# A change to a kernel

A Trainium2 kernel in raw Bass. Each change is traced through the code before it is run; then its result is given, and at the end why.

## The inputs

The reference program's inputs, by name, type and shape:

~~~text
L0_attn_x: float32 [8, 256, 128]
L0_attn_Wq: float32 [512, 128]
L0_attn_Wk: float32 [512, 128]
L0_attn_Wv: float32 [1024, 128]
L0_attn_Wg: float32 [1024, 128]
L0_attn_Wo: float32 [128, 1024]
L0_attn_gn_weight: float32 [1024]
L0_attn_gn_bias: float32 [1024]
L0_ffn_ln1_g: float32 [128]
L0_ffn_ln1_b: float32 [128]
L0_ffn_w_qkv: float32 [128, 384]
L0_ffn_b_qkv: float32 [384]
L0_ffn_w_o: float32 [128, 128]
L0_ffn_b_o: float32 [128]
L0_ffn_ln2_g: float32 [128]
L0_ffn_ln2_b: float32 [128]
L0_ffn_gate_w: float32 [128, 8]
L0_ffn_gate_b: float32 [8]
L0_ffn_W1: float32 [8, 128, 512]
L0_ffn_b1: float32 [8, 512]
L0_ffn_W2: float32 [8, 512, 128]
L0_ffn_b2: float32 [8, 128]
~~~

## The kernel

This version passes the check below. Parts that the changes do not touch are left out, as marked.

~~~python
from contextlib import ExitStack
import numpy as np
import concourse.bass as bass
from concourse import mybir
F32 = mybir.dt.float32
F32R = mybir.dt.float32r
U32 = mybir.dt.uint32
ALU = mybir.AluOpType
ACT = mybir.ActivationFunctionType
AX = mybir.AxisListType
P = 128
SEQ = 256
D = 128
CT = 4
CH = CT * P
CB = CH // SEQ
EPS = 1e-5
HA, DK = 16, 8
VW = 16
# ... lines 20 to 26 stand in the diff
KNOWN = (2, 3, 4)
XRING = 16
PAGE0 = tuple(sum(PAGES[:i]) for i in range(len(PAGES) + 1))
# ... lines 30 to 32 left out
GNW, GNB, G1, L1B, G2, L2B, BV, BQK, BAUG = 0, 8, 16, 17, 18, 19, 20, 21, 23
class Signal:
    def __init__(self, sem, per):
        self.sem, self.per = sem, per
    def __call__(self, n, k):
        return n * self.per + k
def constants(NT):
# ... lines 40 to 47 left out
    for h in range(HR):
        rel = np.arange(P)[None, :] - s
        diag = np.where(rel >= 0, gamma[h] ** np.maximum(rel, 0), 0.0)
# ... lines 51 to 54 left out
    below = np.arange(E)[None, :] < np.arange(E)[:, None]
    page_of = TT * np.arange(E)
    thr = P * (page_of[:, None] + np.arange(TT)[None, :])
    route = np.concatenate([np.arange(E), page_of, thr.reshape(-1), below.reshape(-1), np.arange(max(PAGES))]).astype(np.float32)
    copies = NT * P * np.arange(2)
# ... lines 60 to 71 stand in the diff
        return v.reshape(-1, GA, 4, DK).transpose(0, 2, 3, 1).reshape(-1, P)
    def tiles(v):
        return v.reshape(-1, P, v.shape[1]).transpose(2, 0, 1)
    aug = np.zeros((P, 2), np.float32)
    aug[AUG::32, 1] = 1.0
    qkv, bias = w["L0_ffn_w_qkv"], w["L0_ffn_b_qkv"]
    qk = np.concatenate([w["L0_attn_Wq"], w["L0_attn_Wk"]], 0)
    gn = [w["L0_attn_gn_" + k].reshape(HR, P).T for k in ("weight", "bias")]
# ... lines 80 to 90 left out
def build(nc, a, out):
    x_d = a["L0_attn_x"]
    NTOK = x_d.shape[0] * x_d.shape[1]
    NT = NTOK // P
    NCH = NTOK // CH
    ctx = ExitStack()
    scope = [ctx]
    with ctx:
        def sb(name, shape, dt=F32):
            return scope[0].enter_context(nc.sbuf_tensor(name, shape, dt))
        def sg(name, per):
            return Signal(ctx.enter_context(nc.semaphore(name)), per)
# ... lines 103 to 109 left out
        vec = sb("vec", [P, 25])
# ... lines 111 to 115 left out
        tok = sb("tok", [P, 2, 2, NT], U32)
# ... lines 117 to 122 left out
        vaug = sb("vaug", [P, 2, CT * HA * VW + VW])
# ... lines 124 to 132 left out
        sel = picked.enter_context(nc.sbuf_tensor("sel", [P, 2, 2, GA, P], F32R))
# ... lines 134 to 148 left out
        before = sb("before", [1, E, E])
# ... lines 150 to 172 left out
        ffn_only = ExitStack()
        scope[0] = ffn_only
        scope[0] = tiles_only = ExitStack()
        hTe = sb("hTe", [P, 2, P])
# ... lines 177 to 184 stand in the diff
        hT = sb("hT", [P, CH])
        hi = sb("hi", [P, 2, CH], F32R)
        low = sb("low", [P, 2, CH], F32R)
        qm = sb("qm", [P, 2, SEQ], F32R)
# ... lines 189 to 195 left out
        xn = sb("xn", [P, 2, CT, D])
# ... lines 197 to 219 left out
        qkr = (qr0, qr1), (kr0, kr1)
        turn = sg1[:].rearrange("p (b h) t -> p b h t", b=2)
# ... lines 222 to 228 stand in the diff
        rw_high = sg("rw_high", 0)
        rw_low = sg("rw_low", 0)
        bob = sg("bob", 0)
        weighted = sg("weighted", 0)
# ... lines 233 to 242 stand in the diff
        scattered = [sg("scattered%d" % i, 16 * 2 * CT) for i in range(2)]
        xl = [sg("xl%d" % i, 0) for i in range(XRING)]
        xo = [sg("xo%d" % i, 0) for i in range(8)]
        gathered = [sg("gat%d" % i, 16) for i in range(8)]
        r = {k: sg("r_" + k, v) for k, v in dict(
            stat=8, rstd=CB, z=4, chain_z=CB).items()}
        r.update({k: sg("r_" + k, v) for k, v in dict(
            zTp=1, zh=1, zl=1, qkp=4, qk=4, swap_q=64, swap_k=64, swap_sin=4, cos=4, rot=4, vp=4, vr=4, gp=4, sgT=4, scp=8, sc=8, op=8, ost=16, omv=16,
            chain=8, ors=8, oh=16, ohTp=8, on=8, yT=8, wop=1, x_done=1).items()})
        swapped = r["swap_q"], r["swap_k"]
        stored = ctx.enter_context(nc.semaphore("stored"))
        passed = ctx.enter_context(nc.semaphore("passed"))
# ... lines 255 to 270 left out
        def opens(n):
            return n % NCH == 0
# ... lines 273 to 316 left out
        OTHERS = CT - 1
        SCATTER_AT = 3
# ... lines 319 to 325 stand in the diff
        OPENED = {8: HT, 9: Q, 10: K, 11: V}
        STRIP_AT, SCORES_AT = 12, 16
# ... lines 328 to 333 stand in the diff
        SIN, ADD = (15, 16, 17, 18), (19, 20, 21, 22)
        PLAN = (((0,), (1,)), ((2,), (3,)), ((4,), (5,)), ((6,), (SIN[0],)),
# ... lines 336 to 367 left out
        class SpMoe:
            @staticmethod
            def load(e, rnd, t):
# ... lines 371 to 379 left out
                e.dma_start(xt[:, k % XRING, :].bitcast(U32), xs_d[bass.ds(page * P, P), :]).then_inc(xl[k % XRING].sem, 16)
            @staticmethod
            def experts(e, rnd):
# ... lines 383 to 389 stand in the diff
            def outputs_stored(e, rnd):
                for q in range(8):
# ... lines 392 to 414 left out
                    for gap in range(2):
                        planned(e, SpRet, c, u, gap, before, after)
# ... lines 417 to 422 stand in the diff
            for dst, src in (
                (ident[:], a["c_ident"]), (vec[:], a["vec"]), (wqk[:], a["wqk"]), (wv[:], a["wv"]), (wo[:], a["L0_ffn_w_o"]), (bo_bc[:], a["L0_ffn_b_o"].partition_broadcast(P)),
            ):
                e.dma_start(dst, src).then_inc(ld["w"], 16)
            e.dma_start(x_sb[:, CT:, :], x_tok[:, CT:, :]).then_inc(ld["x"], 16)
            for dst, src in (
                (route[:], a["c_route"]), (gate_w[:], a["L0_ffn_gate_w"]), (gb_bc[:], a["L0_ffn_gate_b"].partition_broadcast(P)),
# ... lines 430 to 441 stand in the diff
                SpMoe.gather(e, 0, c)
# ... lines 443 to 449 stand in the diff
                SpMoe.gather(e, 1, c)
            for c in range(NCH):
# ... lines 452 to 454 left out
        class PoolFfn:
            @staticmethod
            def selections(e, rnd):
                e.memset(sel[:].bitcast(F32), 0.0).then_inc(picks.sem, 1)
# ... lines 459 to 465 stand in the diff
                e.wait_ge(f["stat"].sem, f["stat"](n, 8))
                e.sem_inc(passed)
                e.tensor_scalar(ln_t[:, 1, :], mv[:, b, :, 1], 1.0 + EPS, EPS * EPS, ALU.mult, ALU.add).then_inc(f["chain"].sem, 1)
                e.wait_ge(f["chain"].sem, f["chain"](n, 1))
                e.sem_inc(passed)
                e.tensor_tensor(r12[:, b, :], ln_t[:, 1, :], mhalf[:], ALU.pow).then_inc(f["rstd"].sem, 1)
                e.tensor_scalar(ln_t[:, 0, :], mv[:, b, :, 1], 1.0, EPS, ALU.mult, ALU.add).then_inc(f["chain"].sem, 1)
                e.wait_ge(f["chain"].sem, f["chain"](n, 2))
                e.sem_inc(passed)
                e.tensor_tensor(r1[:, b, :], ln_t[:, 0, :], mhalf[:], ALU.pow).then_inc(f["rstd_x"].sem, 1)
            @staticmethod
            def rstd(e, n):
                e.wait_ge(f["stat2"].sem, f["stat2"](n, 8))
                e.sem_inc(passed)
                e.tensor_scalar(ln_t[:, 5, :], mv2[:, :, 1], 1.0, EPS, ALU.mult, ALU.add).then_inc(f["chain2"].sem, 1)
# ... lines 481 to 484 left out
            def head(e, n):
                if n == 0:
                    e.wait_ge(ld["w"], 16 * NLD_W)
# ... lines 488 to 492 left out
            def steps(e, n):
# ... lines 494 to 498 left out
                e.wait_ge(f["stat"].sem, f["stat"](n, 8))
                e.wait_ge(f["rstd_x"].sem, f["rstd_x"](n, 1))
                if n >= 2:
                    e.wait_ge(f["x1"].sem, f["x1"](n - 2, 1))
                for t in range(CT):
                    e.tensor_scalar(xn[:, b, t, :], x_part(n % NCH, t), mv[:, b, t, 0:1], r1[:, b, t:t + 1], ALU.subtract, ALU.mult).then_inc(f["xn"].sem, 1)
                e.wait_ge(f["xn"].sem, f["xn"](n, 4))
                e.sem_inc(passed)
                e.tensor_tensor(xn[:, b, :, :], xn[:, b, :, :], bo_bc[:].unsqueeze(1).broadcast_to([P, CT, D]), ALU.add).then_inc(f["xnb"].sem, 1)
# ... lines 508 to 520 left out
            def weights(e, n):
                mine = slice(CT * (n % NCH), CT * (n % NCH) + CT)
                e.wait_ge(f["ev"].sem, f["ev"](n, 1))
                e.tensor_scalar(den[:, 0, :], ev[:], 2.0, 2.0, ALU.mult, ALU.add).then_inc(f["gw"].sem, 1)
# ... lines 525 to 531 left out
                e.sem_inc(passed)
                e.tensor_tensor(gw[:, 1, mine], ev[:], gw[:, 0, mine], ALU.mult).then_inc(f["gw"].sem, 1)
        class PoolMoe:
# ... lines 535 to 541 stand in the diff
                    i, k = divmod(j, 2)
                    if half_steps:
                        c, u = half_steps
                        e.wait_ge(f["pexp"].sem, f["pexp"](c, u + at))
                    e.indirect_dma_start(xs_d, bass.IndirectOffsetOnAxis(ap=sidx[:, n % 2, k, i:i + 1], axis=0),
# ... lines 547 to 566 left out
        class PoolRet:
# ... lines 568 to 571 left out
            def norm(e, c):
                for bb in range(CB):
                    half = slice(2 * bb, 2 * bb + 2)
                    e.wait_ge(r["stat"].sem, r["stat"](c, 4 * bb + 4))
                    e.sem_inc(passed)
                    e.tensor_scalar(ln_t[:, 0, half], mv[:, 0, half, 1], 1.0, EPS, ALU.mult, ALU.add).then_inc(r["chain_z"].sem, 1)
                    e.wait_ge(r["chain_z"].sem, r["chain_z"](c, bb + 1))
                    e.sem_inc(passed)
                    e.tensor_tensor(r1[:, 0, half], ln_t[:, 0, half], mhalf[:, 0:2], ALU.pow).then_inc(r["rstd"].sem, 1)
# ... lines 581 to 584 left out
            def steps(e, c, steps, before, after):
                def group_rstd(u):
# ... lines 587 to 590 left out
                    e.tensor_scalar(ors[:, b, 0, :], omv[:, b, :, 1], 1.0, EPS, ALU.mult, ALU.add).then_inc(r["chain"].sem, 1)
# ... lines 592 to 612 left out
        def _(e):
            e.memset(mhalf[:], -0.5).then_inc(zeroed.sem, 1)
            e.memset(vaug[:], 0.0).then_inc(zeroed.sem, 1)
            e.memset(msp[:], 0.0).then_inc(zeroed.sem, 1)
            e.wait_ge(zeroed.sem, 3)
            e.memset(vaug[:, :, 0:CT * HA * VW].rearrange("p b (x w) -> p b x w", w=VW)[:, :, :, DK:DK + 1], 1.0).then_inc(zeroed.sem, 1)
# ... lines 619 to 626 left out
        class DveFfn:
            @staticmethod
            def stats(e, n):
                if n >= 2:
                    e.wait_ge(f["xn"].sem, f["xn"](n - 2, 4))
                norm_stats(e, n, lambda t: x_part(n % NCH, t), st, mv[:, n % 2, :, :], f["stat"])
            @staticmethod
            def rows(e, n):
                e.wait_ge(f["stat"].sem, f["stat"](n, 8))
                e.wait_ge(f["rstd"].sem, f["rstd"](n, 1))
# ... lines 637 to 640 left out
                DveFfn.stats(e, n)
                DveFfn.rows(e, n)
# ... lines 643 to 648 stand in the diff
            def weigh(e, n, s):
                bb, g = divmod(s, GA)
                e.wait_ge(f["oqp"].sem, f["oqp"](n, s + 1))
                o = ps[:, result_bank(n, s), SEQ:2 * SEQ].rearrange("p (q j k) -> p q j k", q=2, k=32)
                e.reciprocal(rec[:, s % 2, :, :], o[:, :, :, DK]).then_inc(f["rec"].sem, 1)
                e.wait_ge(f["rec"].sem, f["rec"](n, s + 1))
                e.tensor_tensor(o_tm[:, 2 * bb:2 * bb + 2, 32 * g:32 * g + 32].rearrange("p q (j k) -> p q j k", k=DK), o[:, :, :, 0:DK],
                                rec[:, s % 2, :, :].unsqueeze(3).broadcast_to([P, 2, 4, DK]), ALU.mult).then_inc(f["o_tm"].sem, 1)
            @staticmethod
            def biggest(e, n, s, pr):
                e.wait_ge(f["s_ps"].sem, f["s_ps"](n, 2 * s + pr + 1))
                e.tensor_reduce(msp[:, s % 2, :, 64 * pr + AUG:64 * pr + AUG + 33:32].rearrange("p q j -> p j q"),
                                ps[:, score_banks(2 * s + pr), :].rearrange("p j (q k) -> p j q k", q=2), AX.X, ALU.max, negate=True).then_inc(f["smax"].sem, 1)
            @staticmethod
            def attended(e, n):
# ... lines 664 to 666 left out
                e.wait_ge(f["xnb"].sem, f["xnb"](n, 1))
                e.tensor_tensor(x1c, ps[:, bank, :], xn[:, n % 2, :, :].rearrange("p t d -> p (t d)"), ALU.add).then_inc(f["x1"].sem, 1)
# ... lines 669 to 673 left out
            def rows2(e, n):
# ... lines 675 to 683 left out
                if n == 0:
                    e.wait_ge(ld["late"], 16 * NLD_LATE)
                c = n % NCH
                e.tensor_copy(rows[:, n % 2, :, :, D:D + 1].bitcast(U32), tok[:, n // NCH, :, CT * c:CT * c + CT].unsqueeze(3)).then_inc(f["z2"].sem, 1)
            @staticmethod
            def halved(e, n):
                xc = x_flat[:, n % NCH * CH:(n % NCH + 1) * CH]
                e.scalar_tensor_tensor(xc, x1[:].rearrange("p t d -> p (t d)"), 0.5, xc, ALU.mult, ALU.add).then_inc(f["half"].sem, 1)
            @staticmethod
            def opened(e, n, u):
# ... lines 694 to 696 left out
                    DveFfn.low_part(e, n, 1, True)
                if STRIP_AT <= u < STRIP_AT + GA:
# ... lines 699 to 706 stand in the diff
                    DveFfn.rows(e, n + 1)
            @staticmethod
            def head(e, n):
                if n:
                    return
                if n == 0:
                    e.wait_ge(ld["w"], 16 * NLD_W)
                    e.wait_ge(zeroed.sem, 4)
                    e.tensor_copy(bvb[:], vec[:, BV:BV + 1].broadcast_to([P, P])).then_inc(bob.sem, 1)
                DveFfn.low_part(e, n, 0, True)
                DveFfn.low_part(e, n, 1, True)
                if n == 0:
                    e.wait_ge(ld["x"], 16)
# ... lines 720 to 727 stand in the diff
                DveFfn.rows(e, n + 1)
                DveFfn.biggest(e, n, 0, 0)
                DveFfn.biggest(e, n, 0, 1)
            @staticmethod
            def steps(e, n):
                old = None if opens(n) else n - 1
                new = None if closes(n) else n + 1
                at = chain(n)
                for s in range(8):
                    bb, g = divmod(s, GA)
                    ahead, known = following(n, s), ranked(n, s)
                    e.wait_ge(f["mTp"].sem, f["mTp"](n, s + 1))
                    e.tensor_tensor(qm[:, s % 2, :], ps[:, 5, 0:SEQ], qp[:, n % 2, g, bb * SEQ:(bb + 1) * SEQ].bitcast(F32), ALU.add).then_inc(f["qm"].sem, 1)
# ... lines 741 to 812 left out
            def center(e, s):
                part = rw_in[:, 2 * s:2 * s + 2, :]
# ... lines 815 to 821 left out
            def split_low(e, s):
                mine = slice(2 * SPLIT[s], 2 * SPLIT[s] + 2)
                e.wait_ge(rw_high.sem, s + 1)
                low = rwl[:, mine, :] if SPLIT[s] < 8 else rwql[:, 2 * SPLIT[s] - 16:2 * SPLIT[s] - 14, :]
# ... lines 826 to 865 left out
        class DveMoe:
# ... lines 867 to 958 left out
            def last_sum(e, rnd, c):
                i, got = CT * c, got_rows(c)
                x0, rest = x_sb[:, i, :], x_sb[:, i + 1:i + CT, :]
# ... lines 962 to 1010 left out
        class DveRet:
# ... lines 1012 to 1026 left out
                    e.bn_stats(st[:, t, :], x_part(c, t)).then_inc(r["stat"].sem, 1)
                for t in two:
                    e.wait_ge(r["stat"].sem, r["stat"](c, 2 * bb + t + 1))
                    e.sem_inc(passed)
                    e.bn_aggr(mv[:, 0, t, :], st[:, t, :]).then_inc(r["stat"].sem, 1)
# ... lines 1032 to 1037 left out
                e.wait_ge(r["stat"].sem, r["stat"](c, 4 * bb + 4))
                e.wait_ge(r["rstd"].sem, r["rstd"](c, bb + 1))
# ... lines 1040 to 1042 left out
            def piece(e, s, c, bb, p):
# ... lines 1044 to 1058 left out
                if p in SIN:
                    b, i = divmod(SIN.index(p), 2)
                    part, turned = swap[:, b, 2 * i:2 * i + 2, :], qkr[b][bb][:, 2 * i:2 * i + 2, :]
# ... lines 1062 to 1064 left out
                    e.tensor_tensor(part, part, sin[:].unsqueeze(1).broadcast_to([P, 2, SEQ]), ALU.mult).then_inc(r["swap_sin"].sem, 1)
                if p in ADD:
                    b, i = divmod(ADD.index(p), 2)
                    part = qkr[b][bb][:, 2 * i:2 * i + 2, :]
                    e.wait_ge(r["swap_sin"].sem, r["swap_sin"](s, 2 * b + i + 1))
                    e.wait_ge(r["cos"].sem, r["cos"](s, 2 * b + i + 1))
                    e.tensor_tensor(part, part if s else turn[:, b, 2 * i:2 * i + 2, :], swap[:, b, 2 * i:2 * i + 2, :], ALU.add).then_inc(r["rot"].sem, 1)
                if p == OUT[1]:
                    e.wait_ge(r["wop"].sem, r["wop"](s, 1))
                    xs = x_flat[:, s * SEQ // P * D:(s + 1) * SEQ // P * D]
                    e.tensor_tensor(xs, ps[:, 5, 0:SEQ // P * D], xs, ALU.add).then_inc(r["x_done"].sem, 1)
# ... lines 1076 to 1115 left out
        def _(e):
            e.wait_ge(ld["x0"], 16)
            run(e, DveFfn, DveMoe, DveRet)
        class ActFfn:
# ... lines 1120 to 1123 left out
            def head_t(e, n, first=False):
                e.wait_ge(f["hTp"].sem, f["hTp"](n, 1))
                e.activation(hT[:], ps[:, extra_bank(n, HT, first), :], ACT.Identity, scale=vec[:, G1:G1 + 1], bias=vec[:, L1B:L1B + 1]).then_inc(f["hT"].sem, 1)
# ... lines 1127 to 1138 stand in the diff
                e.activation(vaug[:, n % 2, 0:CT * HA * VW].rearrange("p (x w) -> p x w", w=VW)[:, :, 0:DK],
                             ps[:, extra_bank(n, V, first), :].rearrange("p (x k) -> p x k", k=DK), ACT.Identity).then_inc(f["vaug"].sem, 1)
            @staticmethod
            def evac_out(e, n, s):
                e.wait_ge(f["pv"].sem, f["pv"](n, s + 1))
                wait_earlier(e, f["oqp"], n, s - 1)
                e.activation(ou[:, s % 2, :], ps[:, result_bank(n, s), 0:SEQ], ACT.Identity).then_inc(f["ou"].sem, 1)
            @staticmethod
            def merged(e, n):
                e.wait_ge(f["oTp"].sem, f["oTp"](n, 1))
                e.activation(oT[:], ps[:, 5, :], ACT.Identity).then_inc(f["oT"].sem, 1)
            @staticmethod
            def head2_t(e, n):
                e.wait_ge(f["h2Tp"].sem, f["h2Tp"](n, 1))
                e.activation(h2n[:], ps[:, 5, :], ACT.Identity, scale=vec[:, G2:G2 + 1], bias=vec[:, L2B:L2B + 1]).then_inc(f["h2n"].sem, 1)
# ... lines 1154 to 1178 left out
            def head(e, n):
                if n:
                    return
                e.wait_ge(ld["w"], 16 * NLD_W)
                e.wait_ge(zeroed.sem, 4)
                ActFfn.head_t(e, n, True)
                ActFfn.high_part(e, n, 0, True)
                ActFfn.high_part(e, n, 1, True)
# ... lines 1187 to 1193 stand in the diff
            def steps(e, n):
                old = None if opens(n) else n - 1
                new = None if closes(n) else n + 1
                def grown(u):
                    e.wait_ge(f["st_ps"].sem, f["st_ps"](n, u + 1))
                    wait_earlier(e, f["pv"], n, u // 2 - 1)
                    e.activation(pt[:, u % 4, :, :], ps[:, 2:4, :], ACT.Exp, scale=float(DK) ** -0.5).then_inc(f["pexp"].sem, 1)
                at = chain(n)
                for s in range(8):
# ... lines 1203 to 1213 left out
                    if old is not None:
                        if s == at["merged"]:
                            ActFfn.merged(e, old)
                        if s == at["head2"]:
                            ActFfn.head2_t(e, old)
                        if s == at["route"]:
                            ActFfn.weights(e, old)
# ... lines 1221 to 1224 left out
                        grown(2 * s + 1)
                    if behind:
# ... lines 1227 to 1237 stand in the diff
            def last_chunk(e, n, now):
                if now == ACT_AT["merged"]:
                    ActFfn.merged(e, n)
                if now == ACT_AT["head2"]:
                    ActFfn.head2_t(e, n)
                if now == ACT_AT["weights"]:
                    ActFfn.weights(e, n)
        class ActMoe:
            @staticmethod
            def turned(e, rnd, t):
# ... lines 1248 to 1251 left out
                e.activation(hTe[:, t % 2, :], ps[:, 6 + t % 2, 0:P], ACT.Identity, scale=vec[:, G2:G2 + 1], bias=vec[:, L2B:L2B + 1]).then_inc(m["xT"].sem, 1)
# ... lines 1253 to 1262 left out
            def experts(e, rnd):
                n = rnd * NCH + NCH - 1
                for t in range(TILES):
# ... lines 1266 to 1270 left out
                    if rnd == 0 and t in SPLIT_AT:
                        i = SPLIT[SPLIT_AT.index(t)]
                        e.wait_ge(ld["rwin"], 16)
                        if i < 4:
                            e.wait_ge(rw_mid.sem, i + 1)
                        e.activation(rwh[:, 2 * i:2 * i + 2, :], rw_in[:, 2 * i:2 * i + 2, :], ACT.Identity).then_inc(rw_high.sem, 1)
# ... lines 1277 to 1279 left out
                if rnd:
                    for c in range(NCH):
                        e.wait_ge(f["gw"].sem, f["gw"](rnd * NCH + c, 4))
                        for k in range(2):
                            e.wait_ge(gathered[2 * c + k].sem, gathered[2 * c + k](rnd + 1, 0))
                            for t in range(1, CT):
                                part = got_rows(c)[:, k, t, :]
                                e.activation(part, part, ACT.Identity, scale=gw[:, k, CT * c + t:CT * c + t + 1]).then_inc(weighted.sem, 1)
        class ActRet:
# ... lines 1289 to 1292 left out
            def piece(e, s, c, bb, p):
                bank = ps[:, 6 + p % 2, :]
                if p == 0:
                    e.wait_ge(r["zTp"].sem, r["zTp"](s, 1))
                    e.activation(zh[:], ps[:, 5, 0:SEQ], ACT.Identity).then_inc(r["zh"].sem, 1)
                if 1 <= p <= 4:
                    b, i = divmod(p - 1, 2)
                    e.wait_ge(r["qkp"].sem, r["qkp"](s, p))
                    e.activation(qkr[b][bb][:, 2 * i:2 * i + 2, :], bank.rearrange("p (h t) -> p h t", h=2), ACT.Identity).then_inc(r["qk"].sem, 1)
                if 9 <= p <= 12:
                    i = p - 9
                    e.wait_ge(r["vp"].sem, r["vp"](s, i + 1))
                    e.activation(vr[:, bb, i // 2, (i % 2) * 512:(i % 2 + 1) * 512], bank, ACT.Identity).then_inc(r["vr"].sem, 1)
# ... lines 1306 to 1311 left out
            def steps(e, c, steps, before, after):
                def normed(u):
# ... lines 1314 to 1316 left out
                    for q in range(2):
                        e.activation(oh[:, b, q, :], ps[:, 2 + b, q * P:(q + 1) * P], ACT.Identity, scale=ors[:, b, 1, q:q + 1]).then_inc(r["oh"].sem, 1)
                def affine(u):
# ... lines 1320 to 1322 left out
                    e.activation(on[:, u % 2, :], ps[:, 4, 0:SEQ], ACT.Identity, scale=vec[:, GNW + h:GNW + h + 1],
                                 bias=vec[:, GNB + h:GNB + h + 1]).then_inc(r["on"].sem, 1)
# ... lines 1325 to 1344 left out
        class PeFfn:
# ... lines 1346 to 1353 left out
            def query_key(e, n, k, first=False):
                e.matmul(ps[:, extra_bank(n, (Q, K)[k], first), :], wqk[:, k, :], hT[:], start=True, stop=True).then_inc(f["qkp"].sem, 1)
            @staticmethod
            def value_rows(e, n, first=False):
                for t in range(CT):
                    last = e.matmul(ps[:, extra_bank(n, V, first), t * D:(t + 1) * D], hT[:, t * P:(t + 1) * P], wv[:], start=True, stop=True)
                last.then_inc(f["vps"].sem, 1)
            @staticmethod
# ... lines 1362 to 1368 stand in the diff
                for q in range(2):
                    last = e.transpose(ps[:, 5, q * P:(q + 1) * P], msp[:, s % 2, q, :], ident[:])
                last.then_inc(f["mTp"].sem, 1)
            @staticmethod
            def scores(e, n, s):
                bb, g = divmod(s, GA)
                lo = bb * SEQ
# ... lines 1376 to 1383 stand in the diff
                        for jj in range(2):
                            j = 32 * (2 * u + jj)
                            last = e.matmul(ps[:, 6 * u + jj, q * SEQ:(q + 1) * SEQ], qp[j:j + 32, n % 2, g, lo + q * P:lo + (q + 1) * P],
                                            kp[j:j + 32, n % 2, g, lo:lo + SEQ], start=True, stop=True)
# ... lines 1388 to 1390 left out
            def scores_t(e, n, s, pr):
                bb, g = divmod(s, GA)
# ... lines 1393 to 1395 left out
                if pr == 0:
                    e.wait_ge(f["qm"].sem, f["qm"](n, s + 1))
# ... lines 1398 to 1402 left out
                last.then_inc(f["st_ps"].sem, 1)
# ... lines 1404 to 1444 left out
            def logits(e, n, bank):
                if n == 0:
                    e.wait_ge(ld["late"], 16 * NLD_LATE)
# ... lines 1448 to 1452 left out
            def opened(e, n, u):
# ... lines 1454 to 1458 left out
                if slot == Q:
                    e.wait_ge(r["vr"].sem, r["vr"](s, 4))
                    e.wait_ge(f["hT"].sem, f["hT"](n, 1))
# ... lines 1462 to 1464 left out
                if slot == V:
                    e.wait_ge(f["low"].sem, f["low"](n, 1))
                    PeFfn.value_rows(e, n, True)
                if STRIP_AT <= u < STRIP_AT + GA:
                    g = u - STRIP_AT
                    if g == 0:
                        e.wait_ge(picks.sem, picks(n // NCH, 7))
# ... lines 1472 to 1485 stand in the diff
                    PeFfn.maxima_t(e, n, 0)
            @staticmethod
            def head(e, n):
                if n:
                    return
                e.wait_ge(ld["w"], 16 * NLD_W)
# ... lines 1492 to 1496 left out
                e.wait_ge(f["hT"].sem, f["hT"](n, 1))
# ... lines 1498 to 1500 left out
                e.wait_ge(picks.sem, picks(n // NCH, 7))
                e.wait_ge(f["low"].sem, f["low"](n, 2))
# ... lines 1503 to 1510 stand in the diff
            @staticmethod
            def extra(e, n, s):
                old = None if opens(n) else n - 1
                new = None if closes(n) else n + 1
                at, known = chain(n), ranked(n, s)
                if s == HT and new is not None:
                    PeFfn.head_t(e, new)
                if s == Q and new is not None:
                    e.wait_ge(f["hT"].sem, f["hT"](new, 1))
# ... lines 1520 to 1535 left out
            def extra_done(e, n, s):
                old = None if opens(n) else n - 1
                new = None if closes(n) else n + 1
                at, known = chain(n), ranked(n, s)
                if s == HT and new is not None:
                    e.wait_ge(f["hT"].sem, f["hT"](new, 1))
                if s == Q and new is not None:
                    e.wait_ge(f["low"].sem, f["low"](new, 1))
                if s == K and new is not None:
                    e.wait_ge(f["low"].sem, f["low"](new, 2))
                if s == V and new is not None:
                    e.wait_ge(f["vaug"].sem, f["vaug"](new, 1))
# ... lines 1548 to 1553 left out
                if s == at["logits"] and old is not None:
                    e.wait_ge(f["lg"].sem, f["lg"](old, 1))
                if known is not None:
                    e.wait_ge(m["pick"].sem, m["pick"](known, 1))
                    e.wait_ge(m["lim"].sem, m["lim"](known, 1))
            @staticmethod
            def steps(e, n):
                new = None if closes(n) else n + 1
# ... lines 1562 to 1582 stand in the diff
                        PeMoe.turned(e, n // NCH, 1)
                    PeFfn.scores_t(e, n, s, 0)
                    PeFfn.extra(e, n, s)
                    if last:
                        PeFfn.scores_t(e, n, s, 1)
                    if behind:
# ... lines 1589 to 1599 stand in the diff
                        PeFfn.out_t(e, *settled(n, s))
                    if last:
                        PeFfn.out_t(e, n, s)
# ... lines 1603 to 1615 left out
        class PeMoe:
            @staticmethod
            def ranks(e, n):
                dst, c = rank_bank(n), n % NCH
                e.wait_ge(f["cum"].sem, f["cum"](n, 4))
                e.matmul(dst, sums[:, 1, :], cum[:, CT * c:CT * c + CT + 1, :].rearrange("p t x -> p (t x)"), start=True, stop=False)
                e.matmul(dst[:, 0:CT * E], sums[:, 0, :], taken[:].rearrange("p t x -> p (t x)"), start=False, stop=True).then_inc(m["rankp"].sem, 1)
# ... lines 1623 to 1638 left out
            def out(e, rnd, t):
                k, s = rnd * TILES + t, stage_of(t)
                if t == 0:
                    e.wait_ge(ld["moe"], 16 * NLD_MOE * (rnd + 1))
# ... lines 1643 to 1668 left out
        class PeRet:
# ... lines 1670 to 1690 left out
            def piece(e, s, c, bb, p):
# ... lines 1692 to 1715 left out
                elif p <= 8:
# ... lines 1717 to 1720 left out
                    high, low, made = (rwh[:, 14 + 2 * p:, :], rwql[:, 2 * p - 2:, :], r["qkp"]) if p <= 4 else (rwh[:, 2 * p - 2:, :], rwl[:, 2 * p - 2:, :], r["gp"])
# ... lines 1722 to 1799 left out
~~~

## The check

Each version is built for the chip and then run in the instruction-level simulator with its race detector on. The run must end, and the outputs must be finite and agree with the reference within bounds. A version can fail by a data race, a semaphore race, a deadlock, NaN or inf, wrong values, a read of memory that it has not written, or a refusal by the build. The simulator fills memory that was never written with NaN and refuses most reads of bytes that still belong to an earlier tile.

## Change 1, to the kernel above

~~~diff
--- before.py
+++ after.py
@@ -20,7 +20,7 @@
 GA = 4
 E, FT = 8, 4
 HR, DR = 8, 64
-AUG = 24
+AUG = 3
 DW = D + 16
 TT = 16
 PAGES = (9, 8, 22)
@@ -60,12 +60,14 @@
     tok = CT * np.arange(P)[:, None, None, None] + np.arange(NT) // CT * CH + np.arange(NT) % CT + 2 * copies[:, None, None] + copies[:, None]
     blank = np.zeros((XPAGES * P, DW), np.uint32)
     blank[:, D] = 4 * NT * P + np.arange(XPAGES * P)
+    aug = np.zeros((2, DK, GA * CH), np.float32)
+    aug[1, 0] = 1.0
     sums = np.concatenate([np.arange(P)[:, None] < np.arange(P)[None, :], np.ones((P, P), bool)], 1)
     return {
         "c_ident": np.eye(P, dtype=np.float32), "c_cos": cos, "c_sin": sin,
         "c_decay": dec.astype(np.float32).reshape(P, HR * 3 * P),
         "c_route": np.tile(route, (P, 1)), "c_sums": sums.astype(np.float32),
-        "c_tok": tok.reshape(P, -1).astype(np.uint32), "c_blank": blank,
+        "c_tok": tok.reshape(P, -1).astype(np.uint32), "c_blank": blank, "c_aug": aug,
     }
 def laid_out(w):
     def by_strip(v):
@@ -177,8 +179,12 @@
         hid = sb("hid", [P, 2, FT, P])
         tiles_only.close()
         scope[0] = ffn_only
-        qp = sb("qp", [P, 2, GA, CH], F32R)
-        kp = sb("kp", [P, 2, GA, CH], F32R)
+        strips = ExitStack()
+        qp = strips.enter_context(nc.sbuf_tensor("qp", [P, 2, GA, CH], F32R))
+        kp = strips.enter_context(nc.sbuf_tensor("kp", [P, 2, GA, CH], F32R))
+        strips.close()
+        qs = sb("qs", [P, 2, GA, CH])
+        ks = sb("ks", [P, 2, GA, CH])
         split = ExitStack()
         rw_in = split.enter_context(nc.sbuf_tensor("rw_in", [P, 24, P], F32))
         split.close()
@@ -222,7 +228,7 @@
         ps = ctx.enter_context(nc.psum_tensor("ps", [P, 8, 512], F32))
         xs_d = nc.dram_tensor("xs", [XPAGES * P, DW], U32, kind="Internal").ap()
         os_d = nc.dram_tensor("os", [4 * NTOK + XPAGES * P, D], F32, kind="Internal").ap()
-        ld = {k: ctx.enter_context(nc.semaphore("ld_" + k)) for k in ("x0", "x", "w", "late", "moe", "rwin", "r", "blank")}
+        ld = {k: ctx.enter_context(nc.semaphore("ld_" + k)) for k in ("x0", "x", "w", "late", "moe", "rwin", "r", "blank", "aug")}
         zeroed = sg("zeroed", 0)
         rw_mean = sg("rw_mean", 0)
         rw_mid = sg("rw_mid", 0)
@@ -233,10 +239,14 @@
         shifted = sg("shifted", 0)
         picks = sg("picks", 7)
         f = {k: sg("f_" + k, v) for k, v in dict(
-            stat=8, rstd=1, rstd_x=1, xn=4, z=4, xnb=1, hTp=1, hT=1, qkp=2, hi=2, low=2, spread=8, strip_q=4, strip_k=4, vps=1, vaug=1,
+            stat=8, rstd=1, rstd_x=1, xn=4, z=4, xnb=1, hTp=1, hT=1, qkp=2, hi=2, low=2, vps=1, vaug=1,
             s_ps=16, smax=16, mTp=8, qm=8, st_ps=16, pexp=16, pv=8, ou=8, oqp=8, rec=8, o_tm=8, oTp=1, oT=1,
             x1p=1, x1=1, stat2=8, rstd2=1, z2=5, h2Tp=1, h2n=1, lgp=1, lg=1, top=4, tix=4, dv=2, ev=1, gw=4, one=2, taken=1, cum=4,
             half=1, x1c=4, x_done=4, chain=2, chain2=1).items()}
+        spread_done = sg("spread_done", 2 * GA)
+        strip_done = sg("strip_q", GA), sg("strip_k", GA)
+        strip_ready = sg("ready_q", GA), sg("ready_k", GA)
+        dealt = sg("dealt_q", 16 * 3 * GA), sg("dealt_k", 16 * 3 * GA)
         m = {k: sg("m_" + k, v) for k, v in dict(
             start=4, rankp=1, pick=1, lim=1, slotf=1, sidx=1, table=16, eid=1, page=1,
             xTp=TILES, xT=TILES, ws=TILES, zps=TILES, hid=FT * TILES, outp=TILES, osb=TILES).items()}
@@ -319,7 +329,8 @@
         WEIGHTS_AT = 18
         CENTER_AT, SPLIT_AT = tuple(range(14, 22, 2)), tuple(range(15, 39, 2))
         SPLIT = (8, 9, 10, 11, 0, 1, 2, 3, 4, 5, 6, 7)
-        SPREAD = {3: ((0, 0), (0, 1)), 4: ((0, 2), (0, 3)), 5: ((1, 0), (1, 1)), 6: ((1, 2), (1, 3))}
+        ROUNDED = {4: ((0, 0), (0, 1)), 5: ((0, 2), (0, 3)), 6: ((1, 0), (1, 1)), 7: ((1, 2), (1, 3))}
+        COPIES = ((0, (0, 1)), (1, (2,))), ((0, (0, 2)), (1, (1,)))
         FIRST_SPREAD = tuple((k, g) for g in range(GA) for k in range(2))
         FIRST_BANK = {HT: 0, Q: 6, K: 7, V: 1}
         SECOND_BANK = {HT: 7, Q: 6, K: 7, V: 6}
@@ -328,6 +339,8 @@
         STRIP_BANK = (7, 6)
         def extra_bank(e_n, slot, first):
             return (SECOND_BANK if e_n else FIRST_BANK)[slot] if first else 5
+        def dealt_to(n):
+            return n - n // NCH - 1
         def first_spread_bank(i):
             return (2, 3, 5)[i % 3]
         PROJ, OUT = 13, (13, 14)
@@ -383,7 +396,8 @@
                 for t in range(TILES):
                     SpMoe.load(e, rnd, t)
                     if rnd == 0 and t == 8:
-                        e.wait_ge(f["spread"].sem, f["spread"](NCH - 1, 8))
+                        for k in range(2):
+                            e.wait_ge(dealt[k].sem, dealt[k](dealt_to(NCH - 1) + 1, 0))
                         e.wait_ge(f["pv"].sem, f["pv"](NCH - 1, 8))
                         e.dma_start(rw_in[:], a["rw"]).then_inc(ld["rwin"], 16)
             @staticmethod
@@ -417,6 +431,26 @@
         def load_experts(e):
             e.dma_start(wpack[:, :, 0:WB2], a["wmoe"]).then_inc(ld["moe"], 16)
             e.dma_start(wpack[:, :, WB2:], a["L0_ffn_b2"].partition_broadcast(P)).then_inc(ld["moe"], 16)
+        def strip_rows(e, rnd):
+            for k in range(2):
+                for j in range(4):
+                    e.dma_start((qs, ks)[k][32 * j + AUG:32 * j + 32:4, 1, :, :].rearrange("p g t -> p (g t)"), a["c_aug"][k]).then_inc(ld["aug"], 16)
+        def deal(e, n):
+            b = n % 2
+            if n % NCH >= 2:
+                e.wait_ge(f["st_ps"].sem, f["st_ps"](n - 2, 16))
+                e.wait_ge(f["qm"].sem, f["qm"](n - 2, 8))
+            for k in range(2):
+                e.wait_ge(f["hi"].sem, f["hi"](n, k + 1))
+                for part, places in COPIES[k]:
+                    if part:
+                        e.wait_ge(f["low"].sem, f["low"](n, k + 1))
+                    for i in places:
+                        for g in range(GA):
+                            e.dma_start((qs, ks)[k][i::4, b, g, :], (hi, low)[part][g::4, k, :].bitcast(F32)).then_inc(dealt[k].sem, 16)
+        def fill_blank(e, part):
+            lines = slice(part * P // 2, (part + 1) * P // 2)
+            e.dma_start(xs_d.rearrange("(p j) d -> p (j d)", p=P)[lines, :], a["c_blank"].rearrange("(p j) d -> p (j d)", p=P)[lines, :]).then_inc(ld["blank"], 16)
         @block.sync
         def _(e):
             e.dma_start(x_sb[:, 0:CT, :], x_tok[:, 0:CT, :]).then_inc(ld["x0"], 16)
@@ -430,12 +464,17 @@
                 (sums[:].rearrange("p a b -> p (a b)"), a["c_sums"]), (tok[:].rearrange("p r k n -> p (r k n)"), a["c_tok"]),
             ):
                 e.dma_start(dst, src).then_inc(ld["late"], 16)
+            strip_rows(e, 0)
             load_experts(e)
             e.dma_start(rwo[:], a["rwo"]).then_inc(ld["r"], 16)
             e.dma_start(decay[:], a["c_decay"].rearrange("p (h k) -> p h k", h=HR)).then_inc(ld["r"], 16)
             e.dma_start(cos[:], a["c_cos"]).then_inc(ld["r"], 16)
             e.dma_start(sin[:], a["c_sin"]).then_inc(ld["r"], 16)
-            e.dma_start(xs_d.rearrange("(p j) d -> p (j d)", p=P), a["c_blank"].rearrange("(p j) d -> p (j d)", p=P)).then_inc(ld["blank"], 16)
+            fill_blank(e, 0)
+            deal(e, 1)
+            fill_blank(e, 1)
+            for n in range(2, NCH):
+                deal(e, n)
             SpMoe.experts(e, 0)
             SpMoe.outputs_stored(e, 0)
             for c in range(3):
@@ -443,7 +482,10 @@
             start_ret(e, SpRet)
             run_ret(e, SpRet)
             e.wait_ge(r["x_done"].sem, 2 * NCH)
+            strip_rows(e, 1)
             load_experts(e)
+            for n in range(NCH + 1, 2 * NCH):
+                deal(e, n)
             SpMoe.experts(e, 1)
             SpMoe.outputs_stored(e, 1)
             for c in range(NCH):
@@ -459,7 +501,7 @@
                 e.wait_ge(picks.sem, picks(rnd, 1))
                 columns = ident[:].rearrange("p (j d g) -> p g j d", d=DK, g=GA)
                 for k, part, i in ((0, 0, 0), (0, 0, 1), (0, 1, 2), (1, 0, 0), (1, 0, 2), (1, 1, 1)):
-                    e.tensor_copy(sel[:, k, part, :, :].rearrange("p g (j i d) -> p g j i d", i=4, d=DK)[:, :, :, i, :], columns).then_inc(picks.sem, 1)
+                    e.tensor_copy(sel[:, k, part, :, :].rearrange("p g (j d i) -> p g j d i", i=4, d=DK)[:, :, :, :, i], columns).then_inc(picks.sem, 1)
             @staticmethod
             def pre(e, n):
                 b = n % 2
@@ -535,7 +577,7 @@
             @staticmethod
             def scatter(e, n, part, half_steps=None):
                 if n == 0:
-                    e.wait_ge(ld["blank"], 16)
+                    e.wait_ge(ld["blank"], 32)
                     e.wait_ge(zeroed.sem, 5)
                 e.wait_ge(m["sidx"].sem, m["sidx"](n, 1))
                 for at, j in enumerate(part):
@@ -643,6 +685,8 @@
             @staticmethod
             def low_part(e, n, k, first=False):
                 e.wait_ge(f["hi"].sem, f["hi"](n, k + 1))
+                if n % NCH >= 2:
+                    e.wait_ge(dealt[k].sem, dealt[k](dealt_to(n), 0))
                 e.scalar_tensor_tensor(low[:, k, :], ps[:, extra_bank(n, (Q, K)[k], first), :], vec[:, BQK + k:BQK + k + 1], hi[:, k, :].bitcast(F32),
                                        ALU.add, ALU.subtract).then_inc(f["low"].sem, 1)
             @staticmethod
@@ -699,8 +743,8 @@
                     g = u - STRIP_AT
                     if g == 0:
                         e.wait_ge(r["yT"].sem, r["yT"](2 * NCH - 2, HR))
-                    e.wait_ge(f["spread"].sem, f["spread"](n, 2 * g + 2))
-                    e.tensor_scalar(kp[:, n % 2, g, :], ps[:, STRIP_BANK[1], :], vec[:, BAUG + 1:BAUG + 2], None, ALU.add).then_inc(f["strip_k"].sem, 1)
+                    e.wait_ge(spread_done.sem, spread_done(n // NCH, 2 * g + 2))
+                    e.tensor_scalar(kp[:, n % 2, g, :], ps[:, STRIP_BANK[1], :], vec[:, BAUG + 1:BAUG + 2], None, ALU.add).then_inc(strip_done[1].sem, 1)
                 if u in (SCORES_AT, SCORES_AT + 1):
                     DveFfn.biggest(e, n, 0, u - SCORES_AT)
                 if u == SCORES_AT + 2:
@@ -720,8 +764,8 @@
                 DveFfn.stats(e, n + 1)
                 for i, (k, g) in enumerate(FIRST_SPREAD):
                     if (k, g) == (1, 0):
-                        e.wait_ge(f["spread"].sem, f["spread"](n, i + 1))
-                        e.tensor_scalar(kp[:, n % 2, g, :], ps[:, first_spread_bank(i), :], vec[:, BAUG + 1:BAUG + 2], None, ALU.add).then_inc(f["strip_k"].sem, 1)
+                        e.wait_ge(spread_done.sem, spread_done(n // NCH, i + 1))
+                        e.tensor_scalar(kp[:, n % 2, g, :], ps[:, first_spread_bank(i), :], vec[:, BAUG + 1:BAUG + 2], None, ALU.add).then_inc(strip_done[1].sem, 1)
                 if n == 0:
                     e.wait_ge(bob.sem, 2)
                     e.tensor_tensor(bo_bc[:], bo_bc[:], ps[:, 4, 0:D], ALU.add).then_inc(bob.sem, 1)
@@ -1127,12 +1171,20 @@
             @staticmethod
             def high_part(e, n, k, first=False):
                 e.wait_ge(f["qkp"].sem, f["qkp"](n, k + 1))
+                if n % NCH >= 2:
+                    e.wait_ge(dealt[k].sem, dealt[k](dealt_to(n), 0))
                 e.activation(hi[:, k, :], ps[:, extra_bank(n, (Q, K)[k], first), :], ACT.Identity, bias=vec[:, BQK + k:BQK + k + 1]).then_inc(f["hi"].sem, 1)
             @staticmethod
             def strip(e, n, i, k, g, bank):
-                e.wait_ge(f["spread"].sem, f["spread"](n, i + 1))
-                dst, done = ((qp, f["strip_q"]), (kp, f["strip_k"]))[k]
+                e.wait_ge(spread_done.sem, spread_done(n // NCH, i + 1))
+                dst, done = (qp, kp)[k], strip_done[k]
                 e.activation(dst[:, n % 2, g, :], ps[:, bank, :], ACT.Identity, bias=vec[:, BAUG + k:BAUG + k + 1]).then_inc(done.sem, 1)
+            @staticmethod
+            def rounded(e, n, k, g):
+                if n % NCH == 1:
+                    e.wait_ge(ld["aug"], 16 * 2 * 4 * (n // NCH + 1))
+                e.wait_ge(dealt[k].sem, dealt[k](dealt_to(n) + 1, 0))
+                e.activation((qp, kp)[k][:, n % 2, g, :], (qs, ks)[k][:, n % 2, g, :], ACT.Identity).then_inc(strip_ready[k].sem, 1)
             @staticmethod
             def value_rows(e, n, first=False):
                 e.wait_ge(f["vps"].sem, f["vps"](n, 1))
@@ -1187,7 +1239,7 @@
                 ActFfn.value_rows(e, n, True)
                 for i, (k, g) in enumerate(FIRST_SPREAD):
                     if (k, g) == (1, 1):
-                        e.wait_ge(f["strip_k"].sem, f["strip_k"](n, 1))
+                        e.wait_ge(strip_done[1].sem, strip_done[1](n // NCH, 1))
                     if (k, g) != (1, 0):
                         ActFfn.strip(e, n, i, k, g, first_spread_bank(i))
             @staticmethod
@@ -1227,11 +1279,11 @@
                         ActFfn.evac_out(e, *behind)
                     if last:
                         ActFfn.evac_out(e, n, s)
-                    if new is not None:
-                        for i, (k, g) in enumerate(SPREAD.get(s, ())):
-                            ActFfn.strip(e, new, GA * k + g, k, g, i)
                     if not last:
                         grown(2 * s + 1)
+                    if new is not None:
+                        for k, g in ROUNDED.get(s, ()):
+                            ActFfn.rounded(e, new, k, g)
                     if closes(n) and s == at["rows2"]:
                         ActFfn.rows2(e, old)
             @staticmethod
@@ -1362,7 +1414,7 @@
             def spread(e, n, k, g, bank):
                 for part, src in enumerate((hi, low)):
                     last = e.matmul(ps[:, bank, :], sel[:, k, part, g, :], src[:, k, :], start=(part == 0), stop=(part == 1))
-                last.then_inc(f["spread"].sem, 1)
+                last.then_inc(spread_done.sem, 1)
             @staticmethod
             def maxima_t(e, n, s):
                 e.wait_ge(f["smax"].sem, f["smax"](n, 2 * s + 2))
@@ -1376,8 +1428,11 @@
                 if opens(n) and s == 0:
                     e.wait_ge(f["vaug"].sem, f["vaug"](n, 1))
                 if opens(n) and s < GA:
-                    e.wait_ge(f["strip_q"].sem, f["strip_q"](n, s + 1))
-                    e.wait_ge(f["strip_k"].sem, f["strip_k"](n, s + 1))
+                    for k in range(2):
+                        e.wait_ge(strip_done[k].sem, strip_done[k](n // NCH, s + 1))
+                if not opens(n) and s < GA:
+                    for k in range(2):
+                        e.wait_ge(strip_ready[k].sem, strip_ready[k](dealt_to(n), s + 1))
                 wait_earlier(e, f["smax"], n, 2 * s)
                 for q in range(2):
                     for u in range(2):
@@ -1472,14 +1527,13 @@
                         e.wait_ge(f["low"].sem, f["low"](n, 2))
                         e.wait_ge(f["vaug"].sem, f["vaug"](n, 1))
                     for k in range(2):
-                        evacuated = (f["strip_q"], f["strip_k"])[k]
                         if g:
-                            e.wait_ge(evacuated.sem, evacuated(n, g))
+                            e.wait_ge(strip_done[k].sem, strip_done[k](n // NCH, g))
                         PeFfn.spread(e, n, k, g, STRIP_BANK[k])
                 if u == SCORES_AT:
                     e.wait_ge(r["sc"].sem, r["sc"](s - 1, 2 * HR))
-                    e.wait_ge(f["strip_q"].sem, f["strip_q"](n, GA))
-                    e.wait_ge(f["strip_k"].sem, f["strip_k"](n, GA))
+                    for k in range(2):
+                        e.wait_ge(strip_done[k].sem, strip_done[k](n // NCH, GA))
                     PeFfn.scores(e, n, 0)
                 if u == SCORES_AT + LAG - 1:
                     e.wait_ge(r["x_done"].sem, s)
@@ -1503,8 +1557,7 @@
                 for i, (k, g) in enumerate(FIRST_SPREAD):
                     if i >= 3:
                         before_k, before_g = FIRST_SPREAD[i - 3]
-                        evacuated = (f["strip_q"], f["strip_k"])[before_k]
-                        e.wait_ge(evacuated.sem, evacuated(n, before_g + 1))
+                        e.wait_ge(strip_done[before_k].sem, strip_done[before_k](n // NCH, before_g + 1))
                     PeFfn.spread(e, n, k, g, first_spread_bank(i))
                     if i == 2:
                         PeFfn.scores(e, n, 0)
@@ -1562,21 +1615,17 @@
                 for s in range(8):
                     ahead, behind = following(n, s), preceding(n, s)
                     if opens(n) and s == 0:
-                        e.wait_ge(f["strip_q"].sem, f["strip_q"](n, 2))
-                        e.wait_ge(f["strip_k"].sem, f["strip_k"](n, 3))
+                        e.wait_ge(strip_done[0].sem, strip_done[0](n // NCH, 2))
+                        e.wait_ge(strip_done[1].sem, strip_done[1](n // NCH, 3))
                     if n != NCH or s:
                         PeFfn.maxima_t(e, n, s)
                     if two_back(n, s):
                         PeFfn.out_t(e, *two_back(n, s))
-                    if new is not None and s - 1 in SPREAD:
-                        k, g = SPREAD[s - 1][1]
-                        evacuated = (f["strip_q"], f["strip_k"])[k]
-                        e.wait_ge(evacuated.sem, evacuated(new, g + 1))
                     if ahead:
                         PeFfn.scores(e, *ahead)
                     if opens(n) and s == 0:
-                        e.wait_ge(f["strip_q"].sem, f["strip_q"](n, GA))
-                        e.wait_ge(f["strip_k"].sem, f["strip_k"](n, GA))
+                        for k in range(2):
+                            e.wait_ge(strip_done[k].sem, strip_done[k](n // NCH, GA))
                     last = closes(n) and s == 7
                     if last:
                         PeMoe.turned(e, n // NCH, 0)
@@ -1589,11 +1638,6 @@
                         PeFfn.values(e, *behind)
                     if last:
                         PeFfn.values(e, n, s)
-                    if new is not None and s in SPREAD:
-                        e.wait_ge(f["smax"].sem, f["smax"](ahead[0], 2 * ahead[1] + 1))
-                        for i, (k, g) in enumerate(SPREAD[s]):
-                            e.wait_ge(f["low"].sem, f["low"](new, k + 1))
-                            PeFfn.spread(e, new, k, g, i)
                     if not last:
                         PeFfn.scores_t(e, n, s, 1)
                     if settled(n, s):
~~~

### Trace

1. Hunks in order.
- `AUG` 24→3: moves `msp` columns and the `aug` bias rows.
- New input `c_aug` [2,8,2048].
- `qp`/`kp` go into a closed stack; `qs`/`ks` (F32, same shape) follow.
- New semaphores `ld["aug"]`, `spread_done`, `strip_done`, `strip_ready`, `dealt`; `f` loses `spread`, `strip_q`, `strip_k`.
- `ROUNDED`, `COPIES` and `dealt_to` are new. The `rw_in` load waits on `dealt`.
- SP gains `strip_rows`, `deal` and a split `fill_blank`; `scatter` waits 32.
- `sel` goes to (j d i) order.
- `low_part` and `high_part` gain `dealt` waits; strips use per-round counters.
- ACT gains `rounded` after `grown(2s+1)`.
- PE `scores` waits `strip_ready`; PE loses the spreads in steps 3 to 6.

2. Memory of `qs`/`ks`. After `strips.close()`, `qs` takes `qp`'s bytes and `ks` takes `kp`'s. Each is 2·4·512·4 = 16384 bytes, so later addresses stay put. `rounded` reads `qs[:, b, g, :]` and writes `qp[:, b, g, :]`, the same elements at equal offsets, one in and one out. It is a legal SBUF-to-SBUF ACT operation, and its output dtype F32R gives the matmul a rounded operand.

3. Does the row mapping agree? `by_strip` orders source partitions (j, d, g), so p = 32j+4d+g. `hi[g::4]` lists 32 rows with m = 8j+d. `qs[i::4]` receives row m at 4m+i = 32j+4d+i. The new `sel` puts (j,d,i) in column 32j+4d+i, the same place. Parts: k=0 has hi at i=0,1 and low at 2; k=1 has hi at 0,2 and low at 1. `COPIES` matches the Pool tuples exactly. The partition step of 4 stands in dim 0 of the DMA, as the Trainium skill's DMA page requires.

4. Aug rows. `biggest` writes `64*pr+3` and +32: columns 3, 35, 67, 99. Transposed, these are rows 32j+3. `aug[AUG::32, 1]` puts 1 there in `kp`, and `aug[1, 0] = 1.0` puts 1 in `ks` at d=0, row 32j+3. The slice 32j+3:32j+32:4 has 8 rows, matching [8,2048]; the g,t dims merge to 2048.

5. `strip_rows` fills only buffer 1. Who writes rows i=3 of buffer 0 before `rounded(2)`? Chunk 0's strips write `qp[:,0]` and `kp[:,0]` on all 128 partitions, with zero `sel` columns plus the bias. `deal` touches only i=0,1,2, so these rows survive to n=2. In round 1, n=4 is written by strips again, which serves n=6, and `strip_rows(e, 1)` serves n=5 and 7. The never-written suspicion ends at the strip's full-partition output.

6. Counts, with `gathered[2c+k]` over 8 entries giving NCH=4. `dealt_to`: 1→0, 2→1, 3→2, 5→3, 6→4, 7→5. A deal issues (2+1)·4 = 12 DMAs per k, 192 = 16·3·GA. `rounded(1)` waits 192, `rounded(3)` 576, `rounded(5)` 768 (deals 1,2,3,5) and `rounded(7)` 1152. `ld["aug"]`: 8 DMAs is 128, and the wait is 128 then 256. Blank: 2·16 = 32, and the halves 0:64 and 64:128 cover P.

7. Can deal n+1's increments fill deal n's wait? The DMA page warns of this when DMAs in flight share a semaphore. `deal(n+1)` waits `f["hi"](n+1, k+1)` for each k. That comes from `high_part(n+1, k)`, which first waits `dealt[k](dealt_to(n+1), 0)`, the complete sum of earlier deals. So k=0 and k=1 are each closed separately. Deal 5 comes after SP's own wait for 576 at t==8.

8. Overwriting `hi`/`low`. For n=2,3,6,7 both writers wait for the earlier deal. For n=1 the earlier readers are the spreads of chunk 0 and `low_part(0)`. The spreads precede `query_key(1)` on PE, matmuls complete in order, and the `qkp` increment gates ACT. PE waited for `low(0)` before spreading. The same holds for n=5 after n=4.

9. Overwriting strips. `deal(2)` writes buffer 0, read by chunk 0's `scores`, `scores_t` and DVE's `qm`. It waits `st_ps(0,16)` and `qm(0,8)`; scores lie before scores_t on PE. `deal(3)` does so for chunk 1, 6 for 4 and 7 for 5. `deal(1)` has no reader before it; `deal(5)` and `strip_rows(1)` come after `x_done` 2·NCH = 8, the last retention addition. Aliases with the retention and expert tiles lie partly in lines left out; the printed waits cover the end of those phases.

10. Readers of the rounded strips. PE waits `strip_ready[k](dealt_to(n), s+1)` for s<4; ACT issues g in order 0..3 per k, so count s+1 means strip s. DVE's `qm` reads `qp` after `mTp`, issued by PE after `scores(n, s)`, hence after readiness. `rounded(2)` reads the DVE-written `kp` rows of chunk 0: ACT waited `strip_done[1]` for 1 there, later strips being its own, then passed through PE's `st_ps`. For n=6, whose chunk-4 `kp` strips are DVE's, PE's strip waits and `st_ps` carry the order.

11. Deadlock trial. Is `following` one ahead? The head issues only `scores(n, 0)`, so step 0 must issue strip 1: yes. ACT step 6 does `grown(13)`, needing PE step 6's second `scores_t`, then rounds k's g=0,1. PE step 7 issues `scores(n+1,0)`, needing count 1 of each: already available. ACT step 7 needs PE step 7's `scores_t(…,1)`, which stands after that scores call. Then scores(n+1,1) needs 2, also from step 6; scores(n+1,2) needs 3, from ACT step 7. No cycle. At step 4 ACT waits for `dealt[0]`, fed by hi and low of k=0; the exact Q and K slots are left out, but the old SPREAD used low(k=0) at step 3 and low(k=1) at step 5, before their new consumers at 4 and 6.

12. SP order. `deal(1)` stands before `fill_blank(e, 1)`; deal(1) needs only chunk 1's projections, while `scatter(0)` needs later routing. No wait returns to Pool's scatter. Chunk 4's opening uses strips, not deals, so SP's wait for `x_done` is not circular.

13. `rw_in` is 12 KiB directly after `ks`, over `hT`, `hi`, `low`, `qm` (2+4+4+2). Its DMA now waits both `dealt` at 576, the last readers of hi/low, and `pv(3,8)`, behind PE's reads of `hT` and `qm`.

14. Removed PE blocks used banks 0 and 1. `scores` keeps its `smax` wait for them, and bank 5 keeps the `low` waits in `extra_done`. No new PSUM access exists in the steps. About five semaphores are added net. A hidden line still naming `f["spread"]` cannot be ruled out, but no printed one remains.

15. Weighing: no failing access emerged. The riskiest new access is the DMA into `qs`/`ks` over strips in use, closed by `e.wait_ge(f["st_ps"].sem, f["st_ps"](n - 2, 16))` with the `qm` wait beside it. The forecast is a pass, with residual risk in aliases of round 1 that are not printed.

Verdict before the run: it passes the check (chance of passing: 82 in 100).

### Result

The version read memory that it had not written, or went out of bounds.

~~~text
RuntimeError: Attempt to read data for sbuf tensor qs (id: 73) accessed memory that's potentially conflicting with
  - qp (line 183, 
~~~

## Trying a fix

The message concerns a read of `qs` (id 73) on bytes that conflict with `qp`, declared at line 183; the rest is cut. `rounded` reads all 128 partitions of `qs[:, n % 2, g, :]`, but `deal` writes only rows with i = 0, 1, 2. For n=2, rows 32j+4d+3 of buffer 0 were last written through `qp` by chunk 0's `strip`. Step 5 counted them as written, yet the bytes belong to `qp`. Buffer 1 has the same slip: `rounded(1)` writes every row through `qp`, and `strip_rows` does not run again before n=3. `ks`/`kp`, n=6 and n=7 match. The whole-partition read in `rounded` sets it off. The repair must write the fourth rows through `qs`/`ks` before every rounding. `deal` already holds the needed waits, and this keeps F32 copies apart from the rounded F32R operands.

~~~diff
--- before.py
+++ after.py
@@ -229,5 +229,5 @@
         xs_d = nc.dram_tensor("xs", [XPAGES * P, DW], U32, kind="Internal").ap()
         os_d = nc.dram_tensor("os", [4 * NTOK + XPAGES * P, D], F32, kind="Internal").ap()
-        ld = {k: ctx.enter_context(nc.semaphore("ld_" + k)) for k in ("x0", "x", "w", "late", "moe", "rwin", "r", "blank", "aug")}
+        ld = {k: ctx.enter_context(nc.semaphore("ld_" + k)) for k in ("x0", "x", "w", "late", "moe", "rwin", "r", "blank")}
         zeroed = sg("zeroed", 0)
         rw_mean = sg("rw_mean", 0)
@@ -247,5 +247,5 @@
         strip_done = sg("strip_q", GA), sg("strip_k", GA)
         strip_ready = sg("ready_q", GA), sg("ready_k", GA)
-        dealt = sg("dealt_q", 16 * 3 * GA), sg("dealt_k", 16 * 3 * GA)
+        dealt = sg("dealt_q", 16 * (3 * GA + 4)), sg("dealt_k", 16 * (3 * GA + 4))
         m = {k: sg("m_" + k, v) for k, v in dict(
             start=4, rankp=1, pick=1, lim=1, slotf=1, sidx=1, table=16, eid=1, page=1,
@@ -432,8 +432,7 @@
             e.dma_start(wpack[:, :, 0:WB2], a["wmoe"]).then_inc(ld["moe"], 16)
             e.dma_start(wpack[:, :, WB2:], a["L0_ffn_b2"].partition_broadcast(P)).then_inc(ld["moe"], 16)
-        def strip_rows(e, rnd):
-            for k in range(2):
-                for j in range(4):
-                    e.dma_start((qs, ks)[k][32 * j + AUG:32 * j + 32:4, 1, :, :].rearrange("p g t -> p (g t)"), a["c_aug"][k]).then_inc(ld["aug"], 16)
+        def strip_rows(e, k, b):
+            for j in range(4):
+                e.dma_start((qs, ks)[k][32 * j + AUG:32 * j + 32:4, b, :, :].rearrange("p g t -> p (g t)"), a["c_aug"][k]).then_inc(dealt[k].sem, 16)
         def deal(e, n):
             b = n % 2
@@ -443,4 +442,5 @@
             for k in range(2):
                 e.wait_ge(f["hi"].sem, f["hi"](n, k + 1))
+                strip_rows(e, k, b)
                 for part, places in COPIES[k]:
                     if part:
@@ -465,5 +465,4 @@
             ):
                 e.dma_start(dst, src).then_inc(ld["late"], 16)
-            strip_rows(e, 0)
             load_experts(e)
             e.dma_start(rwo[:], a["rwo"]).then_inc(ld["r"], 16)
@@ -483,5 +482,4 @@
             run_ret(e, SpRet)
             e.wait_ge(r["x_done"].sem, 2 * NCH)
-            strip_rows(e, 1)
             load_experts(e)
             for n in range(NCH + 1, 2 * NCH):
@@ -1182,6 +1180,4 @@
             @staticmethod
             def rounded(e, n, k, g):
-                if n % NCH == 1:
-                    e.wait_ge(ld["aug"], 16 * 2 * 4 * (n // NCH + 1))
                 e.wait_ge(dealt[k].sem, dealt[k](dealt_to(n) + 1, 0))
                 e.activation((qp, kp)[k][:, n % 2, g, :], (qs, ks)[k][:, n % 2, g, :], ACT.Identity).then_inc(strip_ready[k].sem, 1)
~~~

Each deal now issues 12 + 4 = 16 DMAs per k, 256 on `dealt[k]`, so all 128 partitions are written through `qs` and `ks` before `rounded` reads them. The new writes follow the same `st_ps`, `qm` and `hi` waits, and six deals reach 1536. No memory is added and one semaphore goes. The remaining risk is a fault hidden behind this one, such as a round 1 alias or a semaphore race; a pass is more likely than not. Chance of passing: 77 in 100.

The patched version passed the check.

The run confirms that writing the fourth rows through `qs` and `ks` in every `deal` cures the fault for the check; the patched version was not run on a chip. By the code, the added DMAs put the same 0 or 1 that already stood there into the fourth rows under the new name, so for the result the patch only quiets the check. The run tested all hunks together. Given up is the early, once-per-round fill of constant rows: 48 such DMAs are issued instead of 16, each behind the `hi` wait of its k. No printed line shows another place to mend.

## Why change 1 failed

The deciding rule is stated by the check: most reads of bytes still belonging to an earlier tile are refused; the read in `rounded` is one of them, whatever values the bytes hold. Before the change the strips were written and read as `qp` and `kp` alone, so no read crossed names. By the code, the old bytes already held the intended 0 or 1 in an ordered write at the same address, so this fault would not change a chip's values (not run).

On a chip. Only the checker objects to this; by the code and the pages no harm to the result on a chip follows (not run).

The trace in hindsight. Step 5 asked the right question and closed it wrongly. It said that the rows of buffer 0 "survive to n=2" and ended "at the strip's full-partition output". That proves that the bytes hold the right values, not that they belong to the tensor being read. Step 2 had just recorded the shared bytes. The write through `dst, done = (qp, kp)[k], strip_done[k]`, set against the read in `rounded`, would have shown the difference.

Step 5 also judged the later chunks by surviving values alone, so its statements that chunk 4's strips serve n=6 and that `strip_rows(e, 1)` serves n=7 fail too. Step 10 even said that `rounded(2)` reads `kp` rows of chunk 0, but it checked only the order of that read. Step 15 then said wrongly that no failing access emerged. It named the DMA into strips in use as the riskiest access, although the ACT read of rows that no DMA had renewed was the weaker point.

To carry over. When a change lays a second tensor over the bytes of a first and copies between them in place, check for each read, row by row and on every reuse of the buffer, that the last write used the same tensor name; surviving correct values do not satisfy this check.
